# A change to a kernel

A Trainium2 kernel in raw Bass. Each change is traced through the code before it is run; then its result is given, and at the end why.

## The inputs

From the reference program:

~~~python
kernel_name = 'mk_gnn_resnorm_d1_gnn_r32_957e03'
_drawn_inputs = setup_inputs
def setup_inputs(seed: int=0):
    np.random.seed(seed)
    _w = jnp.asarray
    def _rec_inputs():
        import jax
        import jax.numpy as jnp
        _gk = jax.random.key(seed)
        x = -0.000202 + 1 * jax.random.normal(jax.random.fold_in(_gk, 1), (50000, 128), jnp.float32)
        src = jax.random.randint(jax.random.fold_in(_gk, 2), (50000,), 0, 50000, jnp.int32)
        dst = jnp.minimum((50000 * jax.random.uniform(jax.random.fold_in(_gk, 3), (50000,)) ** 2.0).astype(jnp.int32), 49999)
        _o = jnp.argsort(dst, stable=True)
        src = src[_o]
        dst = dst[_o]
        edge_weight = jax.random.uniform(jax.random.fold_in(_gk, 12), (50000,), jnp.float32, 0.0, 0.999998)
        return (x, src, dst, edge_weight)
    x, src, dst, edge_weight = _rec_inputs()
    def _L0_gnn_setup():
        import jax, jax.numpy as jnp
        import numpy as np
        N, E, H = (50000, 25000, 128)
        LN_EPS = 1e-05
        def layer_norm(x, gamma, beta):
            mu = jnp.mean(x, axis=-1, keepdims=True)
            var = jnp.mean((x - mu) ** 2, axis=-1, keepdims=True)
            return (x - mu) * jax.lax.rsqrt(var + LN_EPS) * gamma + beta
        key = jax.random.key(seed)
        ks = jax.random.split(key, 8)
        sc = 1.0 / np.sqrt(2 * H)
        return {'x': jax.random.normal(ks[0], (N, H), dtype=jnp.float32), 'edge_index': jax.random.randint(ks[1], (2, E), 0, N, dtype=jnp.int64), 'edge_weights': jax.random.uniform(ks[2], (E,), dtype=jnp.float32), 'msg_w': jax.random.normal(ks[3], (2 * H, H), dtype=jnp.float32) * sc, 'msg_b': jnp.zeros((H,), jnp.float32), 'msg_g': jnp.ones((H,), jnp.float32), 'msg_beta': jnp.zeros((H,), jnp.float32), 'upd_w': jax.random.normal(ks[4], (2 * H, H), dtype=jnp.float32) * sc, 'upd_b': jnp.zeros((H,), jnp.float32), 'upd_g': jnp.ones((H,), jnp.float32), 'upd_beta': jnp.zeros((H,), jnp.float32), 'gate_w': jax.random.normal(ks[5], (H, 1), dtype=jnp.float32) / np.sqrt(H), 'gate_b': jnp.zeros((1,), jnp.float32)}
    _L0_gnn_all = _L0_gnn_setup()
    _L0_gnn_in = {k: v for k, v in _L0_gnn_all.items() if k in ('msg_w', 'msg_b', 'msg_g', 'msg_beta', 'upd_w', 'upd_b', 'upd_g', 'upd_beta', 'gate_w', 'gate_b')}
    del _L0_gnn_all
    return {'x': x, 'src': src, 'dst': dst, 'edge_weight': edge_weight, 'L0_gnn_msg_w': _L0_gnn_in['msg_w'], 'L0_gnn_msg_b': _L0_gnn_in['msg_b'], 'L0_gnn_msg_g': _L0_gnn_in['msg_g'], 'L0_gnn_msg_beta': _L0_gnn_in['msg_beta'], 'L0_gnn_upd_w': _L0_gnn_in['upd_w'], 'L0_gnn_upd_b': _L0_gnn_in['upd_b'], 'L0_gnn_upd_g': _L0_gnn_in['upd_g'], 'L0_gnn_upd_beta': _L0_gnn_in['upd_beta'], 'L0_gnn_gate_w': _L0_gnn_in['gate_w'], 'L0_gnn_gate_b': _L0_gnn_in['gate_b']}
def setup_inputs(seed=0):
    import zlib
    import numpy as np
    out = dict(_drawn_inputs(seed))
    spreads = {'L0_gnn_msg_b': (0.0, 0.8),
     'L0_gnn_msg_g': (1.0, 0.6),
     'L0_gnn_msg_beta': (0.0, 0.8),
     'L0_gnn_upd_b': (0.0, 0.1),
     'L0_gnn_upd_g': (1.0, 0.2),
     'L0_gnn_upd_beta': (0.0, 0.297)}
    factors = {}
    for name, (base, spread) in spreads.items():
        noise = np.random.default_rng([zlib.crc32(name.encode()), seed]).standard_normal(out[name].shape)
        drawn = base * np.exp(spread * noise) if base else spread * noise
        out[name] = jnp.asarray(drawn.astype(out[name].dtype))
    for name, factor in factors.items():
        out[name] = (out[name] * factor).astype(out[name].dtype)
    return out
~~~

## The kernel

This version passes the check below. Parts that the changes do not touch are left out, as marked.

~~~python
import numpy as np
import concourse.bass as bass
from concourse import mybir
from contextlib import ExitStack
P = 128
F32 = mybir.dt.float32
BF16 = mybir.dt.bfloat16
I32 = mybir.dt.int32
ALU = mybir.AluOpType
ACT = mybir.ActivationFunctionType
AX = mybir.AxisListType
EPS = 1e-5
COUNT_EPS = 1e-8
def build(nc, x, src, dst, edge_w, msg_w, msg_b, msg_g, msg_beta, upd_w, upd_b, upd_g, upd_beta, gate_w, gate_b, out):
    N, H = x.shape
    E = src.shape[0]
    assert H == P
    BODY = 8
    PAIRS = BODY // 2
    BODIES = -(-E // (P * BODY))
    TILES = BODIES * BODY
    BE = P * BODY
    REST = E - (BODIES - 1) * BE
    LAG = 7
    ROW = H + 1
    SPACE = P * TILES
    TROWS = SPACE + BE
    assert SPACE >= N + P and 0 < REST <= BE and BE == 1024
    LATER = 1.0 / 1024
    ZC = 16
    ZROWS = TROWS // (P * ZC)
    assert ZROWS * P * ZC == TROWS
    GT = 8
    GN = GT * P
    GROUPS = -(-N // GN)
    assert GROUPS == BODIES
    UT = 2
    UNITS = PAIRS * GROUPS
    DELAY = 2 * PAIRS
    PEELED = 5
    XRING = 8
    DEPTH = 9
    table = nc.dram_tensor("table", [TROWS, ROW], F32).ap()
    ctx = ExitStack()
    with ctx:
        def sb(name, shape, dt=F32):
            return ctx.enter_context(nc.sbuf_tensor(name, shape, dt))
        def sem(name):
            return ctx.enter_context(nc.semaphore(name))
        ident = sb("ident", [P, P])
        order = sb("order", [P, P])
        ones3 = sb("ones3", [3, P], BF16)
        zeros = sb("zeros", [P, ZROWS * ROW])
        eps_c = sb("eps_c", [P, 1])
        zero_c = sb("zero_c", [P, 1])
        spare_row = sb("spare_row", [P, 1])
        msg_raw = sb("msg_raw", [P, 2, H])
        msg_wg = sb("msg_wg", [P, 2, 2 * H])
        upd_raw = sb("upd_raw", [P, 2, H])
        upd_wg = sb("upd_wg", [P, 2, 2 * H])
        reverse = sb("reverse", [BODIES, BODIES])
        gate_w_b = sb("gate_w_b", [P, H])
        gate_b_b = sb("gate_b_b", [P, 1])
        neg_mean = sb("neg_mean", [P, 6])
        gains = sb("gains", [P, 2, H])
        betas = sb("betas", [P, 2, H])
        ones_c = sb("ones_c", [P, 1])
        bias_raw = sb("bias_raw", [1, 2, H])
        bias_m = sb("bias_m", [1, 2 * H])
        bias_u = sb("bias_u", [1, 2 * H])
        part_m = sb("part_m", [1, 3, 2 * H], BF16)
        part_u = sb("part_u", [1, 3, 2 * H], BF16)
        bias3_m = sb("bias3_m", [3, 2 * H], BF16)
        bias3_u = sb("bias3_u", [3, 2 * H], BF16)
        src_raw = sb("src_raw", [BODIES, BE], I32)
        dst_raw = sb("dst_raw", [BODIES, BE], I32)
        raw3 = sb("raw3", [BODIES, 3, BE])
        bound_t = sb("bound_t", [P, TILES])
        worst = sb("worst", [P, 2])
        redo_f = sb("redo_f", [1, 1])
        redo = sb("redo", [1, 4], I32)
        src_t = sb("src_t", [P, TILES + BODY], I32)
        dst_t = sb("dst_t", [P, TILES + BODY], I32)
        w_t = sb("w_t", [P, TILES + BODY])
        key_t = sb("key_t", [P, TILES + BODY])
        above_t = sb("above_t", [P, TILES + BODY])
        dgat_t = sb("dgat_t", [P, TILES + BODY])
        src_i = sb("src_i", [P, BODY], I32)
        dst_i = sb("dst_i", [P, BODY], I32)
        key_s = sb("key_s", [P, 2, BODY])
        above_s = sb("above_s", [P, 2, BODY])
        w_s = sb("w_s", [P, 2, BODY])
        rows = sb("rows", [P, BODY, 2, H])
        xT = sb("xT", [P, 2, 4 * P])
        same = sb("same", [P, 4, P])
        dup = sb("dup", [P, BODY])
        pick = sb("pick", [P, BODY])
        scat_i = sb("scat_i", [P, BODY], I32)
        sumsq = sb("sumsq", [P, BODY])
        std = sb("std", [P, BODY])
        rstd = sb("rstd", [P, BODY])
        junk = sb("junk", [P, 2, P])
        z = sb("z", [P, 4, P])
        em = sb("em", [P, 4, P])
        stage = sb("stage", [P, BODY, ROW])
        x_early = sb("x_early", [P, 2, GT, H])
        dot_junk = sb("dot_junk", [P, GT, H])
        dots = sb("dots", [P, 2, GT])
        gates = sb("gates", [P, GROUPS * GT])
        xg = sb("xg", [P, XRING, UT, H])
        tg = sb("tg", [P, XRING, UT, ROW])
        cnt = sb("cnt", [P, 4, 3, UT])
        mg = sb("mg", [P, 4, UT, H])
        nT = sb("nT", [P, 2, 2 * UT, P])
        hg = sb("hg", [P, 4, UT, H])
        yg = sb("yg", [P, 4, UT, H])
        og = sb("og", [P, 4, UT, H])
        nsq = sb("nsq", [P, UT, H])
        ss_u = sb("ss_u", [P, 4, UT])
        std_u = sb("std_u", [P, 4, UT])
        rstd_u = sb("rstd_u", [P, 4, UT])
        gate = sb("gate", [P, 2, GT])
        keep = sb("keep", [P, 2, GT])
        stats = sb("stats", [P, 2, UT, 6])
        mv = sb("mv", [P, 4, UT, 2])
        std_o = sb("std_o", [P, 4, UT])
        rstd_o = sb("rstd_o", [P, 4, UT])
        psum = ctx.enter_context(nc.psum_tensor("psum", [P, 8, 512], F32))
        bank = [psum[:, i, :] for i in range(8)]
        XTb, Yb, Db, Ab = bank[0:4]
        XTn, Yn = bank[4:6], bank[6:8]
        loaded_idx = sem("loaded_idx")
        loaded_w = sem("loaded_w")
        filled = sem("filled")
        setup_step = sem("setup_step")
        zeroed = sem("zeroed")
        consts = sem("consts")
        setup = sem("setup")
        parts_ready = sem("parts_ready")
        bias_placed = sem("bias_placed")
        idx_staged = sem("idx_staged")
        key_staged = sem("key_staged")
        gathered = [sem(f"gathered{u}") for u in range(BODY)]
        transposed = sem("transposed")
        xT_ready = sem("xT_ready")
        y_ready = sem("y_ready")
        squared = sem("squared")
        std_ready = sem("std_ready")
        same_made = sem("same_made")
        picked = sem("picked")
        scat_ready = sem("scat_ready")
        rstd_made = sem("rstd_made")
        z_made = sem("z_made")
        em_made = sem("em_made")
        summed = sem("summed")
        staged = sem("staged")
        scattered = sem("scattered")
        raw_f = sem("raw_f")
        turned = sem("turned")
        tabled = sem("tabled")
        redo_ready = sem("redo_ready")
        redo_summed = sem("redo_summed")
        early_loaded = [sem(f"early_loaded{i}") for i in range(2)]
        padded = sem("padded")
        dots_made = sem("dots_made")
        gates_made = sem("gates_made")
        unit_loaded = [sem(f"unit_loaded{i}") for i in range(XRING)]
        cnt_step = sem("cnt_step")
        scale_ready = sem("scale_ready")
        mean_made = sem("mean_made")
        n_transposed = sem("n_transposed")
        n_xT = sem("n_xT")
        n_y = sem("n_y")
        n_squared = sem("n_squared")
        n_std = sem("n_std")
        n_rstd = sem("n_rstd")
        n_gate = sem("n_gate")
        n_z = sem("n_z")
        n_h = sem("n_h")
        n_sum = sem("n_sum")
        n_stats = sem("n_stats")
        n_mv = sem("n_mv")
        o_std = sem("o_std")
        o_rstd = sem("o_rstd")
        o_done = sem("o_done")
        stored = [sem(f"stored{i}") for i in range(4)]
        block = ctx.enter_context(nc.Block())
        def await_next(eng, sem, count, due, by):
            if isinstance(count, int):
                eng.wait_ge(sem, count)
            else:
                eng.wait_ge(sem, due)
                eng.reg_add(due, due, by)
        def bodies(eng, body, turn=None):
            for i in range(PEELED):
                body(i, i % 2)
            with eng.Fori(0, (BODIES - PEELED) // 2) as h:
                body(2 * h + PEELED, 1)
                body(2 * h + (PEELED + 1), 0)
        def tail(turn):
            for j in range(PAIRS * BODIES - DELAY, UNITS + DEPTH):
                turn(j, j % XRING)
        def once_more(eng, unit, prepare=None, finish=None):
            eng.wait_ge(redo_ready, 4)
            flag = eng.value_load(redo[0:1, 0:1])
            with eng.If(flag > 0):
                if prepare:
                    prepare()
                with eng.Fori(0, GROUPS // 2) as h:
                    for a in range(2):
                        for k in range(PAIRS):
                            s = (PAIRS * (GROUPS + a) + k) % XRING
                            unit(2 * PAIRS * h + (UNITS + PAIRS * a + k), s, 2 * h + a)
                for k in range(PAIRS):
                    unit(2 * UNITS - PAIRS + k, (2 * UNITS - PAIRS + k) % XRING, GROUPS - 1)
                if finish:
                    finish()
        def there(n):
            return not isinstance(n, int) or 0 <= n < UNITS
        def reused(n, ring):
            return not isinstance(n, int) or n >= ring
        def filled_to(n, slot, ring, by):
            return by // ring * (n - slot) + by
        def unit_rows(a, base, kk):
            return a[bass.ds(base, GN), :].rearrange("(p c h) n -> p c (h n)", c=PAIRS, h=UT)[:, kk, :]
        @block.sync
        def _(sp):
            sp.wait_ge(padded, 2)
            for t, a in ((src_raw, src), (dst_raw, dst)):
                sp.dma_start(t[0:BODIES - 1, :], a[0:E - REST].rearrange("(b e) -> b e", e=BE)).then_inc(loaded_idx, 16)
                sp.dma_start(t[BODIES - 1:BODIES, 0:REST], a[E - REST:E].rearrange("(b e) -> b e", b=1)).then_inc(loaded_idx, 16)
            sp.wait_ge(padded, 3)
            sp.dma_start(raw3[0:BODIES - 1, 2, :], edge_w[0:E - REST].rearrange("(b e) -> b e", e=BE)).then_inc(loaded_idx, 16)
            sp.dma_start(raw3[BODIES - 1:BODIES, 2, 0:REST], edge_w[E - REST:E].rearrange("(b e) -> b e", b=1)).then_inc(loaded_idx, 16)
            sp.wait_ge(filled, 1)
            zview = table.rearrange("(p c r) n -> p c (r n)", c=ZC, r=ZROWS)
            for c in range(ZC):
                sp.dma_start(zview[:, c, :], zeros[:, :]).then_inc(zeroed, 16)
            sp.wait_ge(parts_ready, 6)
            for j in range(3):
                sp.dma_start(bias3_m[j:j + 1, :], part_m[:, j, :]).then_inc(bias_placed, 16)
                sp.dma_start(bias3_u[j:j + 1, :], part_u[:, j, :]).then_inc(bias_placed, 16)
            def base_of(m):
                if isinstance(m, int):
                    return max(N - GN * (m + 1), 0)
                return sp.snap(m * -GN + (N - GN))
            def load_early(m, a, base):
                if not isinstance(m, int) or m >= 2:
                    sp.wait_ge(dots_made, GT * (m - 1))
                sp.dma_start(x_early[:, a, :, :].rearrange("p t n -> p (t n)"),
                             x[bass.ds(base, GN), :].rearrange("(p t) n -> p (t n)", t=GT)).then_inc(early_loaded[a], 16)
            def load(n, q, table_base, base, scattered_to=None):
                if reused(n, XRING):
                    used = n - 7 if isinstance(n, int) else sp.snap(n - 7)
                if q % PAIRS == 0 and scattered_to is not None:
                    sp.wait_ge(scattered, scattered_to)
                if reused(n, XRING):
                    sp.wait_ge(n_sum, used)
                sp.dma_start(tg[:, q, :, :].rearrange("p t n -> p (t n)"), unit_rows(table, table_base, q % PAIRS)).then_inc(unit_loaded[q], 16)
                sp.dma_start(xg[:, q, :, :].rearrange("p t n -> p (t n)"), unit_rows(x, base, q % PAIRS)).then_inc(unit_loaded[q], 16)
            def last_stores(n):
                for c in range(n - 4, n):
                    sp.wait_ge(stored[c % 4], filled_to(c, c % 4, 4, 16))
            def store(n, q, last, base):
                sp.wait_ge(o_done, n + 1)
                if last and q % PAIRS == 0:
                    last_stores(n)
                sp.dma_start(unit_rows(out, base, q % PAIRS),
                             og[:, q % 4, :, :].rearrange("p t n -> p (t n)")).then_inc(stored[q % 4], 16)
            def turn(j, q, i, bases):
                if there(j):
                    if q % PAIRS == 0 and not (isinstance(j, int) and j in (0, UNITS - PAIRS)):
                        sp.reg_sub(table_row, table_row, table_step)
                    last = isinstance(j, int) and j >= UNITS - PAIRS
                    load(j, q, table_last if last else sp.snap(table_row), bases[0], 16 * BODY * (i - 1))
                if there(j - 9):
                    back = 5 if q % PAIRS == 0 else 4
                    store(j - 9, (q - 9) % XRING, isinstance(i, int) and i - back == GROUPS - 1, bases[back - 3])
            load_early(0, 0, base_of(0))
            load_early(1, 1, base_of(1))
            sp.wait_ge(redo_ready, 4)
            table_row = sp.alloc_register("table_row")
            sp.reg_mov(table_row, sp.value_load(redo[0:1, 1:2], min_val=0, max_val=SPACE))
            table_step = sp.value_load(redo[0:1, 2:3], min_val=0, max_val=GN)
            table_last = sp.value_load(redo[0:1, 3:4], min_val=0, max_val=SPACE)
            def body(i, a):
                bases = base_of(i - 2), base_of(i - 4), base_of(i - 5), base_of(i + 1)
                for k in range(PAIRS):
                    turn(PAIRS * i + (k - DELAY), (PAIRS * a + k) % XRING, i, bases)
                    if k == 0 and (not isinstance(i, int) or 1 <= i < GROUPS - 1):
                        load_early(i + 1, 1 - a, bases[3])
            for i in range(PEELED):
                body(i, i % 2)
            with sp.Fori(0, (BODIES - PEELED) // 2 - 1) as h:
                body(2 * h + PEELED, 1)
                body(2 * h + (PEELED + 1), 0)
            for i in range(BODIES - 2, BODIES):
                body(i, i % 2)
            tail(lambda j, q: turn(j, q, j // PAIRS + 2, (base_of(j // PAIRS), base_of(j // PAIRS - 2), base_of(j // PAIRS - 3))))
            last_stores(UNITS)
            def unit(n, q, m):
                if q % PAIRS == 0:
                    again[0] = base_of(m)
                load(n, q, again[0], again[0])
                store(n, q, isinstance(m, int), again[0])
            again = [None]
            once_more(sp, unit, finish=lambda: last_stores(2 * UNITS))
        @block.gpsimd
        def _(pool):
            slot_used = pool.alloc_register("slot_used")
            before = pool.alloc_register("before")
            pool.reg_mov(slot_used, BODY * PEELED - BODY + 1)
            pool.reg_mov(before, 16 * (BODY * PEELED - LAG))
            nc.gpsimd.memset(src_raw[:, :], 0).then_inc(padded, 1)
            nc.gpsimd.memset(dst_raw[:, :], N + P - 1).then_inc(padded, 1)
            nc.gpsimd.memset(raw3[:, 2, :], 0.0).then_inc(padded, 1)
            nc.gpsimd.memset(reverse[:, :], 0.0).then_inc(consts, 1)
            nc.gpsimd.memset(ident[:, :], 0.0).then_inc(consts, 1)
            nc.gpsimd.memset(order[:, :], 1.0).then_inc(consts, 1)
            pool.wait_ge(consts, 3)
            nc.gpsimd.affine_select(out=reverse[:, :], in_=reverse[:, :], compare_op=ALU.not_equal, fill=1.0,
                                    base=1 - BODIES, pattern=[[1, BODIES]], channel_multiplier=1).then_inc(consts, 1)
            nc.gpsimd.affine_select(out=ident[:, :], in_=ident[:, :], compare_op=ALU.not_equal, fill=1.0,
                                    base=0, pattern=[[-1, P]], channel_multiplier=1).then_inc(consts, 1)
            nc.gpsimd.affine_select(out=order[:, :], in_=order[:, :], compare_op=ALU.is_ge, fill=LATER,
                                    base=0, pattern=[[1, P]], channel_multiplier=-1).then_inc(consts, 1)
            nc.gpsimd.iota(spare_row[:, :], pattern=[[0, 1]], base=N, channel_multiplier=1,
                           allow_small_or_imprecise_dtypes=True).then_inc(consts, 1)
            nc.gpsimd.iota(bound_t[:, :].rearrange("p (m u) -> p m u", u=BODY), pattern=[[-GN, BODIES], [0, BODY]],
                           base=N, channel_multiplier=0, allow_small_or_imprecise_dtypes=True).then_inc(consts, 1)
            def gather(i, u):
                first = isinstance(i, int) and i == 0
                if u % 4 == 0:
                    pool.wait_ge(idx_staged, 2 * i + (u // 4 + 1))
                if not first:
                    await_next(pool, transposed, BODY * i + (u - BODY + 1), slot_used, 1)
                for j, idx in ((0, src_i), (1, dst_i)):
                    nc.gpsimd.indirect_dma_start(
                        rows[:, u, j, :], None, x, bass.IndirectOffsetOnAxis(ap=idx[:, u:u + 1], axis=0)
                    ).then_inc(gathered[u], 16)
            def scatter(i, u):
                pool.wait_ge(staged, PAIRS * i + (u // 2 + 1))
                pool.wait_ge(scat_ready, 2 * (PAIRS * i + (u // 2 + 1)))
                if isinstance(i, int) and i == 0 and u == 0:
                    pool.wait_ge(zeroed, 16 * ZC)
                else:
                    await_next(pool, scattered, 16 * (BODY * i + u), before, 16)
                nc.gpsimd.indirect_dma_start(
                    table, bass.IndirectOffsetOnAxis(ap=scat_i[:, u:u + 1], axis=0), stage[:, u, :], None,
                    compute_op=ALU.add).then_inc(scattered, 16)
            def body(i, a):
                for u in range(BODY):
                    if u >= LAG:
                        scatter(i, u - LAG)
                    elif not isinstance(i, int) or i > 0:
                        scatter(i - 1, u - LAG + BODY)
                    gather(i, u)
            bodies(pool, body)
            for u in range(BODY - LAG, BODY):
                scatter(BODIES - 1, u)
        @block.tensor
        def _(pe):
            pe.wait_ge(consts, 4)
            for c, b in ((1, XTb), (0, Yb), (2, Db)):
                if c == 2:
                    pe.wait_ge(loaded_idx, 96)
                else:
                    pe.wait_ge(raw_f, 2 - c)
                for u in range(BODY):
                    last = nc.tensor.matmul(b[:, u * BODIES:(u + 1) * BODIES], raw3[:, c, u * P:(u + 1) * P],
                                            reverse[:, :], start=True, stop=True)
                last.then_inc(turned, 1)
            pe.wait_ge(setup, 1)
            nc.tensor.matmul(Ab[0:1, 2 * P:2 * P + 1], worst[:, 1:2], ones_c[:, :], start=True, stop=True).then_inc(redo_summed, 1)
            pe.wait_ge(consts, 8)
            pe.wait_ge(bias_placed, 96)
            pe.wait_ge(tabled, 3)
            def transposes(i, k, a):
                s = PAIRS * i + k
                first = isinstance(s, int) and s == 0
                if k == 0:
                    pe.wait_ge(key_staged, i + 1)
                if not first:
                    pe.wait_ge(same_made, 2 * s)
                for h in range(2):
                    u = 2 * k + h
                    nc.tensor.transpose(Db[:, h * P:(h + 1) * P], key_s[:, a, u:u + 1].broadcast_to([P, P]), ident[:, :])
                if not first:
                    pe.wait_ge(xT_ready, s)
                for h in range(2):
                    u = 2 * k + h
                    pe.wait_ge(gathered[u], 32 * i + 32)
                    for j in range(2):
                        last = nc.tensor.transpose(XTb[:, (2 * h + j) * P:(2 * h + j + 1) * P], rows[:, u, j, :], ident[:, :])
                    last.then_inc(transposed, 1)
            def products(i, k):
                s = PAIRS * i + k
                b = k % 2
                pe.wait_ge(xT_ready, s + 1)
                if not (isinstance(s, int) and s == 0):
                    pe.wait_ge(z_made, 2 * s)
                for h in range(2):
                    o = Yb[:, h * 2 * H:(h + 1) * 2 * H]
                    nc.tensor.matmul(o, ones3[:, :], bias3_m[:, :], start=True, stop=False)
                    nc.tensor.matmul(o, xT[:, b, 2 * h * P:(2 * h + 1) * P], msg_wg[:, 0, :], start=False, stop=False)
                    last = nc.tensor.matmul(o, xT[:, b, (2 * h + 1) * P:(2 * h + 2) * P], msg_wg[:, 1, :], start=False, stop=True)
                last.then_inc(y_ready, 1)
            def sums(s, b):
                pe.wait_ge(em_made, 2 * s + 2)
                if not isinstance(s, int) or s >= 1:
                    pe.wait_ge(staged, s)
                for h in range(2):
                    q = 2 * b + h
                    last = nc.tensor.matmul(Ab[:, h * P:(h + 1) * P], same[:, q, :], em[:, q, :], start=True, stop=True)
                last.then_inc(summed, 1)
            def unit_transposes(n, q):
                pe.wait_ge(unit_loaded[q], filled_to(n, q, XRING, 32))
                pe.wait_ge(mean_made, n + 1)
                if reused(n, 2):
                    pe.wait_ge(n_xT, n - 1)
                for t in range(UT):
                    nc.tensor.transpose(XTn[q % 2][:, 2 * t * P:(2 * t + 1) * P], xg[:, q, t, :], ident[:, :])
                    last = nc.tensor.transpose(XTn[q % 2][:, (2 * t + 1) * P:(2 * t + 2) * P], mg[:, q % 4, t, :], ident[:, :])
                last.then_inc(n_transposed, 1)
            def unit_products(n, q):
                pe.wait_ge(n_xT, n + 1)
                if reused(n, 2):
                    pe.wait_ge(n_z, n - 1)
                for t in range(UT):
                    o = Yn[q % 2][:, t * 2 * H:(t + 1) * 2 * H]
                    nc.tensor.matmul(o, ones3[:, :], bias3_u[:, :], start=True, stop=False)
                    nc.tensor.matmul(o, nT[:, q % 2, 2 * t, :], upd_wg[:, 0, :], start=False, stop=False)
                    last = nc.tensor.matmul(o, nT[:, q % 2, 2 * t + 1, :], upd_wg[:, 1, :], start=False, stop=True)
                last.then_inc(n_y, 1)
            def body(i, a):
                for k in range(PAIRS):
                    n = PAIRS * i + (k - DELAY - 3)
                    q = (PAIRS * a + k - 3) % XRING
                    transposes(i, k, a)
                    if there(n):
                        unit_transposes(n, q)
                    if not (isinstance(i, int) and i == 0 and k == 0):
                        sums(PAIRS * i + (k - 1), (k - 1) % 2)
                    products(i, k)
                    if there(n):
                        unit_products(n, q)
            bodies(pe, body)
            sums(PAIRS * BODIES - 1, 1)
            def unit(n, q, m=None):
                unit_transposes(n, q)
                unit_products(n, q)
            def turn(j, q):
                if there(j - 3):
                    unit(j - 3, (q - 3) % XRING)
            tail(turn)
            once_more(pe, unit)
        @block.scalar
        def _(act):
            act.dma_start(msg_raw[:, :, :], msg_w.rearrange("(a p) n -> p a n", p=P)).then_inc(loaded_w, 16)
            act.dma_start(upd_raw[:, :, :], upd_w.rearrange("(a p) n -> p a n", p=P)).then_inc(loaded_w, 16)
            act.dma_start(gate_w_b[:, :], gate_w.rearrange("n a -> a n").broadcast_to([P, H])).then_inc(loaded_w, 16)
            for j, (g, b) in enumerate(((msg_g, msg_beta), (upd_g, upd_beta))):
                act.dma_start(gains[:, j, :], g.rearrange("(a n) -> a n", a=1).broadcast_to([P, H])).then_inc(loaded_w, 16)
                act.dma_start(betas[:, j, :], b.rearrange("(a n) -> a n", a=1).broadcast_to([P, H])).then_inc(loaded_w, 16)
            act.dma_start(bias_raw[:, 0, :], msg_b.rearrange("(a n) -> a n", a=1)).then_inc(loaded_w, 16)
            act.dma_start(bias_raw[:, 1, :], upd_b.rearrange("(a n) -> a n", a=1)).then_inc(loaded_w, 16)
            act.dma_start(gate_b_b[:, :], gate_b.rearrange("(a n) -> a n", a=1).broadcast_to([P, 1])).then_inc(loaded_w, 16)
            act.wait_ge(setup, 1)
            def evacuate(i, k):
                s = PAIRS * i + k
                act.wait_ge(transposed, 2 * s + 2)
                if not isinstance(s, int) or s >= 2:
                    act.wait_ge(y_ready, s - 1)
                nc.scalar.activation(xT[:, k % 2, :], XTb[:, :], ACT.Copy).then_inc(xT_ready, 1)
            def variances(i, k):
                s = PAIRS * i + k
                act.wait_ge(y_ready, s + 1)
                if not isinstance(s, int) or s >= 1:
                    act.wait_ge(squared, 2 * s)
                for h in range(2):
                    u = 2 * k + h
                    nc.scalar.activation(junk[:, h, :], Yb[:, h * 2 * H:h * 2 * H + H], ACT.Square,
                                         accum_out=sumsq[:, u:u + 1]).then_inc(squared, 1)
                act.wait_ge(squared, 2 * s + 2)
                nc.scalar.activation(std[:, 2 * k:2 * k + 2], sumsq[:, 2 * k:2 * k + 2], ACT.Sqrt, bias=eps_c[:, :],
                                     scale=1.0 / H).then_inc(std_ready, 1)
            def sums(s, k):
                act.wait_ge(summed, s + 1)
                if not isinstance(s, int) or s >= PAIRS:
                    act.wait_ge(scattered, 32 * s + 16 * (2 - BODY))
                nc.scalar.activation(stage[:, 2 * k:2 * k + 2, 0:H], Ab[:, 0:2 * P].rearrange("p (h n) -> p h n", h=2),
                                     ACT.Copy).then_inc(staged, 1)
            def make_gates(m, a):
                act.wait_ge(dots_made, GT * m + GT)
                nc.scalar.activation(gates[:, bass.ds(GT * m, GT)], dots[:, a, :], ACT.Sigmoid,
                                     bias=gate_b_b[:, :]).then_inc(gates_made, 1)
            def evacuate_unit(n, q):
                act.wait_ge(n_transposed, n + 1)
                if reused(n, 2):
                    act.wait_ge(n_y, n - 1)
                nc.scalar.activation(nT[:, q % 2, :, :].rearrange("p t n -> p (t n)"), XTn[q % 2][:, :], ACT.Copy).then_inc(n_xT, 1)
            def variances_unit(n, q):
                act.wait_ge(n_y, n + 1)
                if reused(n, 4):
                    act.wait_ge(n_std, n - 3)
                if reused(n, 1):
                    act.wait_ge(n_squared, UT * n)
                for t in range(UT):
                    nc.scalar.activation(nsq[:, t, :], Yn[q % 2][:, 2 * t * H:2 * t * H + H], ACT.Square,
                                         accum_out=ss_u[:, q % 4, t:t + 1]).then_inc(n_squared, 1)
                act.wait_ge(n_squared, UT * n + UT)
                if reused(n, 4):
                    act.wait_ge(n_rstd, n - 3)
                nc.scalar.activation(std_u[:, q % 4, :], ss_u[:, q % 4, :], ACT.Sqrt, scale=1.0 / H, bias=eps_c[:, :]).then_inc(n_std, 1)
            def gated(n, q, m):
                act.wait_ge(n_z, n + 1)
                act.wait_ge(n_gate, 2 * m + 2)
                for t in range(UT):
                    c = UT * (q % PAIRS) + t
                    last = nc.scalar.activation(hg[:, q % 4, t, :], hg[:, q % 4, t, :], ACT.Relu,
                                                scale=gate[:, q // PAIRS, c:c + 1])
                last.then_inc(n_h, 1)
            def std_out(n, q):
                act.wait_ge(n_mv, n + 1)
                if reused(n, 4):
                    act.wait_ge(o_rstd, n - 3)
                nc.scalar.activation(std_o[:, q % 4, :], mv[:, q % 4, :, 1], ACT.Sqrt, bias=eps_c[:, :]).then_inc(o_std, 1)
            def body(i, a):
                for k in range(PAIRS):
                    j = PAIRS * i + (k - DELAY)
                    q = PAIRS * a + k
                    evacuate(i, k)
                    if there(j - 5):
                        gated(j - 5, (q - 5) % XRING, i - 4 if k == 0 else i - 3)
                    if k == 1 and not (isinstance(i, int) and i == 0):
                        make_gates(i - 1, 1 - a)
                    if there(j - 3):
                        evacuate_unit(j - 3, (q - 3) % XRING)
                    if not (isinstance(i, int) and i == 0 and k == 0):
                        sums(PAIRS * i + (k - 1), (k - 1) % PAIRS)
                    variances(i, k)
                    if there(j - 7):
                        std_out(j - 7, (q - 7) % XRING)
                    if there(j - 3):
                        variances_unit(j - 3, (q - 3) % XRING)
            bodies(act, body)
            sums(PAIRS * BODIES - 1, PAIRS - 1)
            make_gates(GROUPS - 1, (GROUPS - 1) % 2)
            def turn(j, q):
                if there(j - 5):
                    gated(j - 5, (q - 5) % XRING, (j - 5) // PAIRS)
                if there(j - 7):
                    std_out(j - 7, (q - 7) % XRING)
                if there(j - 3):
                    evacuate_unit(j - 3, (q - 3) % XRING)
                    variances_unit(j - 3, (q - 3) % XRING)
            tail(turn)
            def unit(n, q, m):
                evacuate_unit(n, q)
                variances_unit(n, q)
                gated(n, q, m + GROUPS)
                std_out(n, q)
            once_more(act, unit)
        @block.vector
        def _(dve):
            stats_made = dve.alloc_register("stats_made")
            dve.reg_mov(stats_made, PAIRS * PEELED - DELAY - 6 + 1)
            done = [0]
            step = setup_step
            def link(ins):
                done[0] += 1
                ins.then_inc(step, 1)
                dve.wait_ge(step, done[0])
            nc.vector.memset(zeros[:, :], 0.0).then_inc(filled, 1)
            link(nc.vector.memset(ones3[:, :], 1.0))
            link(nc.vector.memset(ones_c[:, :], 1.0))
            link(nc.vector.memset(eps_c[:, :], EPS))
            dve.wait_ge(loaded_idx, 96)
            nc.vector.tensor_copy(raw3[:, 1, :], dst_raw[:, :]).then_inc(raw_f, 1)
            nc.vector.tensor_copy(raw3[:, 0, :], src_raw[:, :]).then_inc(raw_f, 1)
            dve.wait_ge(consts, 8)
            def tiles_in_order(b):
                return b[:, 0:TILES].rearrange("p (u m) -> p m u", u=BODY)
            def whole(t):
                return t[:, 0:TILES].rearrange("p (m u) -> p m u", u=BODY)
            for t in (dgat_t, src_t, key_t, w_t, above_t):
                link(nc.vector.memset(t[:, TILES:], 0))
            dve.wait_ge(turned, 1)
            nc.vector.tensor_copy(whole(key_t), tiles_in_order(XTb)).then_inc(tabled, 1)
            dve.wait_ge(tabled, 1)
            link(nc.vector.tensor_scalar(dgat_t[:, 0:TILES], key_t[:, 0:TILES], float(N - 1), None, ALU.min))
            dve.wait_ge(turned, 2)
            nc.vector.tensor_copy(whole(src_t), tiles_in_order(Yb)).then_inc(tabled, 1)
            dve.wait_ge(tabled, 2)
            def stage_idx(i, h):
                lo = BODY * i + 4 * h
                nc.vector.tensor_copy(src_i[:, 4 * h:4 * h + 4], src_t[:, bass.ds(lo, 4)])
                nc.vector.tensor_copy(dst_i[:, 4 * h:4 * h + 4], dgat_t[:, bass.ds(lo, 4)]).then_inc(idx_staged, 1)
            stage_idx(0, 0)
            stage_idx(0, 1)
            dve.wait_ge(turned, 3)
            nc.vector.tensor_copy(whole(w_t), tiles_in_order(Db)).then_inc(tabled, 1)
            link(nc.vector.tensor_scalar(above_t[:, 0:TILES], key_t[:, 0:TILES], spare_row[:, :], None, ALU.subtract))
            link(nc.vector.tensor_tensor(bound_t[:, :], dgat_t[:, 0:TILES], bound_t[:, :], ALU.subtract))
            link(nc.vector.tensor_reduce(worst[:, 0:1], bound_t[:, :], AX.X, ALU.max))
            link(nc.vector.tensor_scalar(worst[:, 1:2], worst[:, 0:1], 0.0, None, ALU.is_ge))
            dve.wait_ge(loaded_w, 16 * 10)
            for j, (raw, cen) in enumerate(((msg_raw, msg_wg), (upd_raw, upd_wg))):
                for a in range(2):
                    c = 2 * j + a
                    link(nc.vector.tensor_reduce(neg_mean[:, c:c + 1], raw[:, a, :], AX.X, ALU.add))
                    link(nc.vector.tensor_scalar(neg_mean[:, c:c + 1], neg_mean[:, c:c + 1], -1.0 / H, None, ALU.mult))
                    link(nc.vector.tensor_scalar(cen[:, a, 0:H], raw[:, a, :], neg_mean[:, c:c + 1], None, ALU.add))
                    link(nc.vector.tensor_tensor(cen[:, a, H:2 * H], cen[:, a, 0:H], gains[:, j, :], ALU.mult))
            for j, row in enumerate((bias_m, bias_u)):
# ... lines 616 to 620 left out
            made = 0
            for row, parts in ((bias_m, part_m), (bias_u, part_u)):
                for j in range(3):
                    made = made + 1
                    nc.vector.tensor_copy(parts[:, j, :], row[:, :]).then_inc(parts_ready, 1)
                    dve.wait_ge(parts_ready, made)
                    link(nc.vector.tensor_tensor(row[:, :], row[:, :], parts[:, j, :], ALU.subtract))
            nc.vector.memset(zero_c[:, :], 0.0).then_inc(setup, 1)
# ... lines 629 to 646 left out
            def mean(n, q):
                dve.wait_ge(scale_ready, n + 1)
                if reused(n, 4):
                    dve.wait_ge(n_transposed, n - 3)
                for t in range(UT):
                    last = nc.vector.tensor_scalar(mg[:, q % 4, t, :], tg[:, q, t, 0:H], cnt[:, q % 4, 2, t:t + 1], None, ALU.mult)
                last.then_inc(mean_made, 1)
            def group_gates(m, a, again):
                if again or not isinstance(m, int) or m >= 2:
                    dve.wait_ge(n_sum, PAIRS * (m - 1) + (UNITS if again else 0))
                if not again:
                    dve.wait_ge(gates_made, m + 1)
                these = gates[:, bass.ds(GT * m, GT)]
                nc.vector.tensor_copy(gate[:, a, :], these).then_inc(n_gate, 1)
                nc.vector.tensor_scalar(keep[:, a, :], these, -1.0, 2.0, ALU.mult, ALU.add).then_inc(n_gate, 1)
            def root_update(n, q):
                dve.wait_ge(n_std, n + 1)
                if reused(n, 4):
                    dve.wait_ge(n_z, n - 3)
                nc.vector.reciprocal(rstd_u[:, q % 4, :], std_u[:, q % 4, :]).then_inc(n_rstd, 1)
            def norm_update(n, q):
                dve.wait_ge(n_rstd, n + 1)
                if reused(n, 4):
                    dve.wait_ge(n_sum, n - 3)
                for t in range(UT):
                    last = nc.vector.scalar_tensor_tensor(
                        hg[:, q % 4, t, :], Yn[q % 2][:, (2 * t + 1) * H:(2 * t + 2) * H], rstd_u[:, q % 4, t:t + 1],
                        betas[:, 1, :], ALU.mult, ALU.add)
                last.then_inc(n_z, 1)
            def residual(n, q, m):
                dve.wait_ge(n_h, n + 1)
                dve.wait_ge(n_gate, 2 * m + 2)
                if reused(n, 4):
                    dve.wait_ge(o_done, n - 3)
                for t in range(UT):
                    c = UT * (q % PAIRS) + t
                    last = nc.vector.scalar_tensor_tensor(
                        yg[:, q % 4, t, :], xg[:, q, t, :], keep[:, q // PAIRS, c:c + 1], hg[:, q % 4, t, :], ALU.mult, ALU.add)
                last.then_inc(n_sum, 1)
            def moments(n, q):
                if reused(n, 2):
                    dve.wait_ge(n_mv, n - 1)
                dve.wait_ge(n_sum, n + 1)
                for t in range(UT):
                    last = nc.vector.bn_stats(stats[:, q % 2, t, :], yg[:, q % 4, t, :])
                last.then_inc(n_stats, 1)
            def aggregate(n, q):
                if reused(n, 4):
                    dve.wait_ge(o_done, n - 3)
                await_next(dve, n_stats, n + 1, stats_made, 1)
                for t in range(UT):
                    last = nc.vector.bn_aggr(mv[:, q % 4, t, :], stats[:, q % 2, t, :])
                last.then_inc(n_mv, 1)
            def root_out(n, q):
                dve.wait_ge(o_std, n + 1)
                if reused(n, 4):
                    dve.wait_ge(o_done, n - 3)
                nc.vector.reciprocal(rstd_o[:, q % 4, :], std_o[:, q % 4, :]).then_inc(o_rstd, 1)
            def norm_out(n, q):
                dve.wait_ge(o_rstd, n + 1)
                if reused(n, 4):
                    dve.wait_ge(stored[q % 4], filled_to(n - 4, q % 4, 4, 16))
                for t in range(UT):
                    last = nc.vector.tensor_scalar(og[:, q % 4, t, :], yg[:, q % 4, t, :], mv[:, q % 4, t, 0:1],
                                                   rstd_o[:, q % 4, t:t + 1], ALU.subtract, ALU.mult)
                last.then_inc(o_done, 1)
            def gate_dots(m, a, k):
                if k == 0:
                    dve.wait_ge(early_loaded[a], filled_to(m, a, 2, 16))
                    if not isinstance(m, int) or m >= 2:
                        dve.wait_ge(gates_made, m - 1)
                    if not isinstance(m, int) or m >= 1:
                        dve.wait_ge(dots_made, GT * m)
                for t in (2 * k, 2 * k + 1):
                    nc.vector.scalar_tensor_tensor(dot_junk[:, t, :], x_early[:, a, t, :], 1.0, gate_w_b[:, :], ALU.mult, ALU.mult,
                                                   accum_out=dots[:, a, t:t + 1]).then_inc(dots_made, 1)
            def stage_keys(i, a):
                if not isinstance(i, int) or i >= 2:
                    dve.wait_ge(em_made, BODY * (i - 1))
                    dve.wait_ge(scat_ready, BODY * (i - 1))
                lo = BODY * i
                nc.vector.tensor_copy(above_s[:, a, :], above_t[:, bass.ds(lo, BODY)])
                nc.vector.tensor_copy(w_s[:, a, :], w_t[:, bass.ds(lo, BODY)])
                nc.vector.tensor_copy(key_s[:, a, :], key_t[:, bass.ds(lo, BODY)]).then_inc(key_staged, 1)
# ... lines 731 to 830 left out
_INS = ["x", "src", "dst", "edge_weight", "L0_gnn_msg_w", "L0_gnn_msg_b", "L0_gnn_msg_g", "L0_gnn_msg_beta",
        "L0_gnn_upd_w", "L0_gnn_upd_b", "L0_gnn_upd_g", "L0_gnn_upd_beta", "L0_gnn_gate_w", "L0_gnn_gate_b"]
def kernel(**inputs):
# ... lines 834 to 839 left out
    for name in _INS:
        a = _np.ascontiguousarray(inputs[name])
        arrays[f"in_{name}_dram"] = a
        args.append(nc.dram_tensor(f"in_{name}_dram", a.shape, _mybir.dt.from_np(a.dtype), kind="ExternalInput").ap())
    args.append(nc.dram_tensor("out_0_dram", inputs["x"].shape, _mybir.dt.float32, kind="ExternalOutput").ap())
# ... lines 845 to 848 left out
~~~

## The check

Each version is built for the chip and then run in the instruction-level simulator with its race detector on. The run must end, and the outputs must be finite and agree with the reference within bounds. A version can fail by a data race, a semaphore race, a deadlock, NaN or inf, wrong values, a read of memory that it has not written, or a refusal by the build. The simulator fills memory that was never written with NaN and refuses most reads of bytes that still belong to an earlier tile.

## Change 1, to the kernel above

~~~diff
--- before.py
+++ after.py
@@ -21,7 +21,7 @@
     TILES = BODIES * BODY
     BE = P * BODY
     REST = E - (BODIES - 1) * BE
-    LAG = 7
+    LAG = 6
     ROW = H + 1
     SPACE = P * TILES
     TROWS = SPACE + BE
@@ -225,6 +225,13 @@
             return a[bass.ds(base, GN), :].rearrange("(p c h) n -> p c (h n)", c=PAIRS, h=UT)[:, kk, :]
         @block.sync
         def _(sp):
+            zview = table.rearrange("(p c r) n -> p c (r n)", c=ZC, r=ZROWS)
+            def zero(c):
+                if c >= 2:
+                    sp.wait_ge(zeroed, 16 * (c - 1))
+                sp.dma_start(zview[:, c, :], zeros[:, :]).then_inc(zeroed, 16)
+            sp.wait_ge(filled, 1)
+            zero(0)
             sp.wait_ge(padded, 2)
             for t, a in ((src_raw, src), (dst_raw, dst)):
                 sp.dma_start(t[0:BODIES - 1, :], a[0:E - REST].rearrange("(b e) -> b e", e=BE)).then_inc(loaded_idx, 16)
@@ -232,14 +239,6 @@
             sp.wait_ge(padded, 3)
             sp.dma_start(raw3[0:BODIES - 1, 2, :], edge_w[0:E - REST].rearrange("(b e) -> b e", e=BE)).then_inc(loaded_idx, 16)
             sp.dma_start(raw3[BODIES - 1:BODIES, 2, 0:REST], edge_w[E - REST:E].rearrange("(b e) -> b e", b=1)).then_inc(loaded_idx, 16)
-            sp.wait_ge(filled, 1)
-            zview = table.rearrange("(p c r) n -> p c (r n)", c=ZC, r=ZROWS)
-            for c in range(ZC):
-                sp.dma_start(zview[:, c, :], zeros[:, :]).then_inc(zeroed, 16)
-            sp.wait_ge(parts_ready, 6)
-            for j in range(3):
-                sp.dma_start(bias3_m[j:j + 1, :], part_m[:, j, :]).then_inc(bias_placed, 16)
-                sp.dma_start(bias3_u[j:j + 1, :], part_u[:, j, :]).then_inc(bias_placed, 16)
             def base_of(m):
                 if isinstance(m, int):
                     return max(N - GN * (m + 1), 0)
@@ -277,6 +276,8 @@
                     back = 5 if q % PAIRS == 0 else 4
                     store(j - 9, (q - 9) % XRING, isinstance(i, int) and i - back == GROUPS - 1, bases[back - 3])
             load_early(0, 0, base_of(0))
+            for c in range(1, ZC):
+                zero(c)
             load_early(1, 1, base_of(1))
             sp.wait_ge(redo_ready, 4)
             table_row = sp.alloc_register("table_row")
@@ -465,6 +466,10 @@
             act.dma_start(bias_raw[:, 0, :], msg_b.rearrange("(a n) -> a n", a=1)).then_inc(loaded_w, 16)
             act.dma_start(bias_raw[:, 1, :], upd_b.rearrange("(a n) -> a n", a=1)).then_inc(loaded_w, 16)
             act.dma_start(gate_b_b[:, :], gate_b.rearrange("(a n) -> a n", a=1).broadcast_to([P, 1])).then_inc(loaded_w, 16)
+            act.wait_ge(parts_ready, 6)
+            for j in range(3):
+                act.dma_start(bias3_m[j:j + 1, :], part_m[:, j, :]).then_inc(bias_placed, 16)
+                act.dma_start(bias3_u[j:j + 1, :], part_u[:, j, :]).then_inc(bias_placed, 16)
             act.wait_ge(setup, 1)
             def evacuate(i, k):
                 s = PAIRS * i + k
~~~

### Trace

1. The diff, in order.
 - `LAG = 7` becomes `LAG = 6`. It touches `before`, the placement of `scatter`, and the final scatter loop.
 - SP start: `zview` and `zero(c)` are defined. `zero(0)` is issued after `filled` >= 1, ahead of the index loads. From c = 2 on there is a wait on `zeroed`.
 - The block with 16 zero DMAs and 6 bias DMAs leaves its old place on SP, together with `sp.wait_ge(filled, 1)` and `sp.wait_ge(parts_ready, 6)`.
 - `zero(1)` to `zero(15)` go between `load_early(0, ...)` and `load_early(1, ...)`.
 - The 6 bias DMAs go to ACT, behind `act.wait_ge(parts_ready, 6)` and before `act.wait_ge(setup, 1)`.

2. Constants. E = 50000 and BE = 1024 give BODIES = 49. REST = 50000 - 49152 = 848. The dynamic loops cover bodies 5 to 48 in 22 trips of two.

3. LAG, which scatters are issued. In body i, u = 6 and 7 issue `scatter(i, 0)` and `scatter(i, 1)`. For i > 0, u = 0 to 5 issue `scatter(i - 1, u + 2)`, slots 2 to 7. Body 0 issues only slots 0 and 1; body 1 issues (0,2) to (0,7), then (1,0) and (1,1). After body 48, `range(BODY - LAG, BODY)` = 2 to 7 finishes the body. Each scatter occurs once, in order.

4. LAG, the register. `before` starts at 16 * (40 - 6) = 544. The first dynamic scatter is body 5, u = 0: scatter(4, 2), which needs 16 * (32 + 2) = 544. The register matches, and each use adds 16. After body 48 the arguments are Python integers again: 16 * (384 + 2) = 6176, where 48 * 8 + 2 = 386 scatters have been issued. `slot_used` does not contain LAG: it starts at 33, and gather(5, 0) needs 40 + 0 - 7 = 33.

5. LAG, can Pool now wait for a gather it has not issued? Scatter of flat slot 2p comes before gather 2p + 6, so gathers through 2p + 5 are out: pairs through p + 2 are complete. With LAG 7 the gathers through 2p + 6 were out, again pairs through p + 2 complete. PE's sums(p) comes after transposes of pair p + 1, and ACT's `sums` comes after `evacuate` of pair p + 1; both need gathers only through 2p + 3. The odd slot 2p + 1 uses the same `staged` count as 2p. The main DVE body producing `scat_ready` is left out, but the set of complete pairs available to it is unchanged. No new cycle comes from LAG.

6. ACT's stage reuse: `act.wait_ge(scattered, 32 * s + 16 * (2 - BODY))`. At s = 4 this is 32, meaning scatters 0 and 1, issued at body 0, u = 6 and 7. The scatters are serial because every one after the first waits for the full previous count, so this intermediate value names one set of DMAs.

7. Bias DMAs on ACT. `parts_ready` is incremented six times by DVE after `loaded_w` reaches 160. ACT issues all ten of those loads before its new wait, and nothing DVE needs before the six parts comes from ACT later. The sources `part_m` and `part_u` are complete at count 6. PE still waits for `bias_placed` >= 96 = 6 * 16. ACT then waits for `setup`, which follows on DVE. That move closes, with HWDGE still issuing the copies.

8. SP order. `filled` is DVE's first compute instruction's increment, with no wait before it, so the earlier wait on SP cannot deadlock. `zeros` is then written for every zero DMA. The index loads still follow `padded` 2 and 3. `load_early(0)` and `load_early(1)` have their own semaphores and integer m < 2, so they have no `dots_made` wait. The zero DMAs cover disjoint `zview[:, c, :]` slices and only read `zeros`. The removed `parts_ready` wait guarded only the bias copies, which carry it to ACT.

9. First table use. Pool's first scatter waits for `zeroed` >= 16 * 16 = 256, the total of all sixteen. Later scatters chain from it, and table loads wait on `scattered`. Table data is therefore ordered.

10. The new waits inside `zero`: `if c >= 2: sp.wait_ge(zeroed, 16 * (c - 1))`. Which DMAs can be in flight there?
 - c = 0: DMA 0 issued, no wait.
 - c = 1: DMA 1 issued, no wait on `zeroed`. The waits on `padded` between them say nothing about DMA 0.
 - c = 2: wait for 16 with DMAs 0 and 1 both issued, possible total 32.
 Count 16 may consist of DMA 0's sixteen increments, DMA 1's sixteen, or a mixture such as 9 and 7.

11. Does queue order settle which increments these are? Both DMAs are issued on SP, but the Trainium skill's DMA page says completion is not FIFO per issuing engine. It also says that two DMAs in flight sharing one semaphore let a wait on an intermediate value pass through the later one's engine completions. No order between DMA 0's and DMA 1's increments follows from issuing both on SP.

12. Middle and last trips. At c = 8 the wait is for 112 with eight issued, total 128. Even if the earlier counts are taken at face value, 112 can be met with any one DMA's share missing. At c = 15 the wait is for 224 with fifteen issued, total 240. Every wait from c = 2 to 15 has this slack of 16, so each can be met by different increments.

13. Is there harm to data? None: the wait only limits issue, and step 9's full count protects the table. The fault would be in the semaphore itself, not in memory. The comparison with the other DMA semaphores is telling: `stored` has four, `unit_loaded` eight, `early_loaded` two, `gathered` eight, and `loaded_idx`, `loaded_w` and `bias_placed` are waited on only at full totals. Every printed wait on a DMA semaphore names a complete set of issued DMAs, apart from the new one.

14. Deadlock through these waits: the DMAs complete unaided, so the counts arrive. Bounds: c runs 0 to 15 with `ZC` = 16, shapes unchanged, no new buffer.

15. Weighing. LAG, the bias move and the order of early loads are consistent. The one exposed place is `sp.wait_ge(zeroed, 16 * (c - 1))`, first at c = 2, where increments of DMA 0 and DMA 1 are unordered and either can satisfy 16. It is present on every build and met in the setup phase, before any scatter. The forecast is a semaphore race report; the remaining chance of passing is that a check tolerates a throttle whose outcome guards no memory.

Verdict before the run: it fails with a semaphore race (chance of passing: 14 in 100).

### Result

The version failed with a semaphore race.

~~~text
SemaphoreRace: SP (I-65) waits for semaphore $104 zeroed >= 16, which can be met by SP (I-53) (incremented it to 16) and also by SP (I-63) (incremented it to 32): on hardware the wait may pass after either.
~~~

## Trying a fix

Step 10 found it: at c = 2 SP's wait for `zeroed` >= 16 (I-65) can be met by zero(0) (likely I-53, to 16) or zero(1) (likely I-63, to 32). A repair has to count each in-flight DMA separately; two alternating semaphores keep the depth of two.

~~~diff
--- before.py
+++ after.py
@@ -134,5 +134,5 @@
         filled = sem("filled")
         setup_step = sem("setup_step")
-        zeroed = sem("zeroed")
+        zeroed = [sem(f"zeroed{i}") for i in range(2)]
         consts = sem("consts")
         setup = sem("setup")
@@ -229,6 +229,6 @@
             def zero(c):
                 if c >= 2:
-                    sp.wait_ge(zeroed, 16 * (c - 1))
-                sp.dma_start(zview[:, c, :], zeros[:, :]).then_inc(zeroed, 16)
+                    sp.wait_ge(zeroed[c % 2], 16 * (c // 2))
+                sp.dma_start(zview[:, c, :], zeros[:, :]).then_inc(zeroed[c % 2], 16)
             sp.wait_ge(filled, 1)
             zero(0)
@@ -344,5 +344,6 @@
                 pool.wait_ge(scat_ready, 2 * (PAIRS * i + (u // 2 + 1)))
                 if isinstance(i, int) and i == 0 and u == 0:
-                    pool.wait_ge(zeroed, 16 * ZC)
+                    for half in zeroed:
+                        pool.wait_ge(half, 8 * ZC)
                 else:
                     await_next(pool, scattered, 16 * (BODY * i + u), before, 16)
~~~

Before zero(c), its semaphore has c // 2 DMAs issued on it, and the wait asks for exactly 16 * (c // 2), so no later increment can meet it. Eight DMAs per semaphore total 128 = 8 * ZC, which Pool awaits on both before the first scatter. The patch adds one semaphore. The remaining risk is a fault with LAG 6 in the left-out DVE lines, hidden by the first report; it looks small. Chance of passing: 87 in 100.

The patched version passed the check.

The run confirms that with one semaphore per parity the report is gone and no other fault shows in the simulator; the patched version was not run on a chip. The patch cures the fault and keeps up to two zero DMAs in flight, though each wait now names DMA c - 2 instead of any missing share. The forecast's view of the left-out DVE lines was a guess. The try's sentence that a repair has to count each in-flight DMA separately is too strict: dropping the waits inside `zero`, or waiting there for all the DMAs issued so far, would also leave no ambiguous count, but the first gives up the throttle and the second leaves only one zero DMA in flight.

## Why change 1 failed

The deciding rule is in the message: a wait on a semaphore must not be open to being met by either of two unordered increments. The Trainium skill's DMA page supports it: completion is not FIFO per issuing engine, and two DMAs in flight on one semaphore can fill each other's count. Before the change, only Pool's full total was awaited.

No data harm on a chip follows from the code (not run). The waits only throttle issue, the slices are disjoint, `zeros` is only read, and Pool's `16 * ZC` = 256 is the full total before the first scatter. The original kernel issued all sixteen with only that full wait.

The trace in hindsight. The forecast was right. Steps 10 and 11 decided it. Recounted and sound: 544, 6176 and 33 for the registers, 112 of 128 at c = 8, 224 of 240 at c = 15, 256 at the scatter. Two side statements are too wide, and neither bears on the verdict. Step 2's 22 trips of two hold for Pool, PE and ACT, but SP's loop runs 21 trips over bodies 5 to 46, and bodies 47 and 48 are unrolled. Step 12 says that at c = 8 any one DMA's share can be missing even with the earlier counts at face value; at face value the wait for 96 at c = 7 already covers DMAs 0 to 5, so the missing share could only be that of DMA 6 or 7. The patched version leaves the lag, the moved bias copies and the load order untouched, so the doubts in steps 3 to 8 are settled for the simulator. Step 5 partly rested on the left-out DVE body, which it stated. Step 13's finding that no data is at risk holds.

To carry over. When a change adds waits that throttle a series of DMAs on one semaphore, compare each awaited count with the total of all DMAs issued so far. If it is smaller, the wait names definite completions only where every increment that it does not count is ordered after the wait or after the increments that it counts, as with the serial scatters. Otherwise it races, even where it guards no data.
